# A change to a kernel

A Trainium2 kernel in raw Bass. Each change is traced through the code before it is run; then its result is given, and at the end why.

## The inputs

From the reference program:

~~~python
kernel_name = 'mk_adaln_d2_jaxref_r8_8f4403'
~~~

The reference program's inputs, by name, type and shape:

~~~text
L0_attn_x: float32 [2, 1024, 128]
L0_attn_w_qkv: float32 [384, 128]
L0_attn_w_proj: float32 [128, 128]
L0_attn_b_proj: float32 [128]
L0_attn_lambda_q1: float32 [4]
L0_attn_lambda_k1: float32 [4]
L0_attn_lambda_q2: float32 [4]
L0_attn_lambda_k2: float32 [4]
L0_attn_sub_norm_w: float32 [8]
L0_ffn_Wqkv: float32 [6, 128, 3072]
L0_ffn_q_scale: float32 [6, 64]
L0_ffn_k_scale: float32 [6, 64]
L0_ffn_Wo: float32 [6, 1024, 128]
L0_ffn_ln_g: float32 [6, 128]
L0_ffn_ln_b: float32 [6, 128]
L0_ffn_W1: float32 [6, 128, 682]
L0_ffn_b1: float32 [6, 682]
L0_ffn_W2: float32 [6, 341, 128]
L0_ffn_b2: float32 [6, 128]
L0_c: float32 [2, 128]
L0_wmod: float32 [128, 768]
L1_attn_Wq: float32 [128, 1024]
L1_attn_Wk: float32 [128, 1024]
L1_attn_Wv: float32 [128, 1024]
L1_attn_Wo: float32 [1024, 128]
L1_attn_bo: float32 [128]
L1_ffn_router_indices: int32 [256, 2]
L1_ffn_routing_weights: float32 [256, 8]
L1_ffn_gate_up_proj: float32 [8, 128, 256]
L1_ffn_gate_up_proj_bias: float32 [8, 256]
L1_ffn_down_proj: float32 [8, 128, 128]
L1_ffn_down_proj_bias: float32 [8, 128]
L1_c: float32 [2, 128]
L1_wmod: float32 [128, 768]
~~~

## The kernel

This version passes the check below. Parts that the changes do not touch are left out, as marked.

~~~python
from contextlib import ExitStack
import numpy as np
import concourse.bass as bass
from concourse import mybir
ALU = mybir.AluOpType
ACT = mybir.ActivationFunctionType
AX = mybir.AxisListType
F32 = mybir.dt.float32
BF16 = mybir.dt.bfloat16
I32 = mybir.dt.int32
ds = bass.ds
P = 128
D = 128
BATCHES, N = 2, 1024
# ... lines 15 to 17 left out
DEPTH = 6
HEADS_B, DH, W = 16, 64, 32
INNER = HEADS_B * DH
# ... lines 21 to 25 left out
GROUPS = BATCHES * N // GROUP
HEADS_A, HD_A = 16, 4
# ... lines 28 to 35 left out
TERMS = 6
# ... lines 37 to 49 left out
    half = np.arange(0, DH, 2, dtype=np.float32)
# ... lines 51 to 66 left out
    before = np.where(k >= a, 0.0, -1e30)
# ... lines 68 to 74 left out
def layer_norm(nc, tag, res, src, dst, scale, shift, groups, width, eps, update=None, staggered=False):
    mean_mat, ident = res["mean_mat"], res["ident"]
    chunks = width // P
    with nc.cleanup_on_exit(), ExitStack() as ctx:
        def sb(name, shape, dt=F32):
            return ctx.enter_context(nc.sbuf_tensor(tag + name, shape, dt))
        def sem(name):
            return nc.alloc_semaphore(tag + name)
# ... lines 83 to 131 left out
        def _(dve):
            for n, (at, batch) in enumerate(groups):
                if update is None:
                    dve.sem_inc(updated, 1)
                else:
                    other, gain = update
                    dve.scalar_tensor_tensor(out=src[:, at:at + width], in0=other[:, at:at + width], scalar=gain[:, batch:batch + 1],
                                             in1=src[:, at:at + width], op0=ALU.mult, op1=ALU.add).then_inc(updated, 1)
# ... lines 140 to 146 left out
            for n, (at, batch) in enumerate(groups):
# ... lines 148 to 154 left out
                dve.tensor_tensor(normed[n % 2][:], centred[n % 2][:], ps_spread[n % 2][:, 0:width], ALU.mult).then_inc(normed_ready, 1)
                dve.wait_ge(normed_ready, n + 1)
                if staggered:
                    dve.tensor_scalar(dst[0:64, at:at + width], normed[n % 2][0:64], scale[0:64, batch:batch + 1], shift[0:64, batch:batch + 1],
                                      ALU.mult, ALU.add)
                    dve.tensor_scalar(dst[64:P, at + 1:at + 1 + width], normed[n % 2][64:P], scale[64:P, batch:batch + 1], shift[64:P, batch:batch + 1],
                                      ALU.mult, ALU.add).then_inc(done, 1)
                else:
                    dve.tensor_scalar(dst[:, at:at + width], normed[n % 2][:], scale[:, batch:batch + 1], shift[:, batch:batch + 1],
                                      ALU.mult, ALU.add).then_inc(done, 1)
STATE_GROUPS = [(group_column(n), n // 2) for n in range(GROUPS)]
def load_and_modulate(nc, res, x_in, consts_in, c_in, wmod_in):
    x, ident, mod = res["x"], res["ident"], res["mod"]
    with nc.cleanup_on_exit(), ExitStack() as ctx:
        def sb(name, shape, dt=F32):
            return ctx.enter_context(nc.sbuf_tensor("p_" + name, shape, dt))
        def sem(name):
            return nc.alloc_semaphore("p_" + name)
# ... lines 173 to 238 left out
        def _(dve):
# ... lines 240 to 252 left out
            dve.tensor_scalar(negative[:], gates, -1.0, None, ALU.mult).then_inc(steps, 1)
            dve.tensor_scalar(sign[:], gates, 0.0, 2.0, ALU.is_ge, ALU.mult).then_inc(steps, 1)
# ... lines 255 to 260 left out
            dve.scalar_tensor_tensor(out=mod[:, :, 2::3, :], in0=sign[:], scalar=-1.0, in1=size[:], op0=ALU.add, op1=ALU.mult).then_inc(steps, 1)
def project_maps(nc, res, h, ins):
    ident = res["ident"]
    terms_q, terms_k, v_aug = res["terms_q"], res["terms_k"], res["v_aug"]
    with nc.cleanup_on_exit(), ExitStack() as ctx:
        def sb(name, shape, dt=F32):
            return ctx.enter_context(nc.sbuf_tensor("q_" + name, shape, dt))
        def sem(name):
            return nc.alloc_semaphore("q_" + name)
# ... lines 270 to 298 left out
        def _(sp):
            sp.dma_start(w_rows[:, 0:3, :], ins["L0_attn_w_qkv"].rearrange("(a p) n -> p a n", p=P)).then_inc(loaded, 16)
            sp.dma_start(w_rows[:, 3, :], ins["L0_attn_w_proj"]).then_inc(loaded, 16)
            for i, name in enumerate(("q1", "k1", "q2", "k2")):
                sp.dma_start(lam_in[:, i, :], ins["L0_attn_lambda_" + name].rearrange("(o n) -> o n", o=1).to_broadcast([P, HD_A])).then_inc(small_loaded, 16)
# ... lines 304 to 306 left out
            for i, (to, names) in enumerate(((terms_q, TERMS_Q), (terms_k, TERMS_K))):
                rows = to.rearrange("(b m) (d t) n -> t b (m d) n", b=BATCHES, t=TERMS)
# ... lines 309 to 311 left out
                for t, name in enumerate(names):
                    for b in range(BATCHES):
                        sp.dma_start(rows[t, b], split[name][i][:, b * N:b * N + N]).then_inc(terms_out, 16)
# ... lines 315 to 340 left out
        def _(act):
            for G in range(2 * GROUPS):
# ... lines 343 to 345 left out
                act.activation(split["hi"][i][:, cols], ps_qk[G % 2][:], ACT.Copy).then_inc(hi_ready, 1)
                act.wait_ge(rest_ready, G + 1)
                act.activation(split["mid"][i][:, cols], rest[G % 2][:], ACT.Copy).then_inc(mid_ready, 1)
            act.wait_ge(ones_set, 1)
            for n in range(GROUPS):
                act.wait_ge(v_ready, n + 1)
                act.activation(v_aug[:, 4 * n:4 * n + 4, :, 0:VD_A], ps_v[n % 2][:].rearrange("p c (h e) -> p c h e", e=VD_A), ACT.Copy).then_inc(v_held, 1)
# ... lines 353 to 355 left out
        def _(dve):
# ... lines 357 to 368 left out
            dve.tensor_tensor(lam_products[:], lam_in[:, 0::2, :], lam_in[:, 1::2, :], ALU.mult).then_inc(lam_steps, 1)
# ... lines 370 to 375 left out
            dve.tensor_scalar(res["w_proj"][:], ps_w[:, 3, :], norm_w[:, 0:1], (1.0 - LAMBDA_INIT) * SHRINK, ALU.mult, ALU.mult).then_inc(lam_steps, 1)
            gate = res["mod"][:, 0, 2, :]
            dve.tensor_scalar(res["gated_bias"][:], gate, res["proj_bias"][:, 0:1], None, ALU.mult).then_inc(lam_steps, 1)
def join_maps(nc, res):
    x, joined, head_mean, ident = res["x"], res["joined"], res["head_mean"], res["ident"]
    with nc.cleanup_on_exit(), ExitStack() as ctx:
        def sb(name, shape, dt=F32):
            return ctx.enter_context(nc.sbuf_tensor("j_" + name, shape, dt))
        def sem(name):
            return nc.alloc_semaphore("j_" + name)
# ... lines 386 to 426 left out
        def _(dve):
# ... lines 428 to 432 left out
            def join(n):
# ... lines 434 to 437 left out
                dve.tensor_tensor(mean[n % 2][:], joined[b][:, 0, :, lo:lo + GROUP], ps_inv[:], ALU.mult).then_inc(mean_ready, 1)
                dve.wait_ge(mean_ready, n + 1)
                dve.scalar_tensor_tensor(out=diff[n % 2][:], in0=mean[n % 2][:, 1], scalar=res["minus_lam"][:, 0:1], in1=mean[n % 2][:, 0],
                                         op0=ALU.mult, op1=ALU.add).then_inc(diff_ready, 1)
# ... lines 442 to 445 left out
            def keep(n):
# ... lines 447 to 451 left out
                dve.scalar_tensor_tensor(out=kept[n % 2][:], in0=ps_ms[:].unsqueeze(3).to_broadcast([P, CH, HEADS_A, VD_A]), scalar=OVERFLOW_A,
                                         in1=inv_rms[n % 2][:].unsqueeze(3).to_broadcast([P, CH, HEADS_A, VD_A]),
                                         op0=ALU.is_lt, op1=ALU.mult).then_inc(kept_ready, 1)
# ... lines 455 to 459 left out
            for n in range(GROUPS):
# ... lines 461 to 467 left out
                dve.tensor_tensor(normed[n % 2][:], diff[n % 2][:], ps_kept[:], ALU.mult).then_inc(normed_ready, 1)
# ... lines 469 to 472 left out
        def _(act):
            def widen(n):
# ... lines 475 to 477 left out
                act.activation(inv_wide[n % 2][:].rearrange("p s c h e -> p (s c h) e"),
                               inv[n % 2][:].rearrange("p s c h -> p (s c h)").unsqueeze(2).to_broadcast([P, 2 * CH * HEADS_A, VD_A]), ACT.Copy).then_inc(inv_widened, 1)
# ... lines 480 to 537 left out
def attention_maps(nc, res):
    terms_q, terms_k, v_aug, joined, ident = res["terms_q"], res["terms_k"], res["v_aug"], res["joined"], res["ident"]
    with nc.cleanup_on_exit(), ExitStack() as ctx:
        def sb(name, shape, dt=F32):
            return ctx.enter_context(nc.sbuf_tensor("a_" + name, shape, dt))
        def pb(name, shape, dt=F32):
            return ctx.enter_context(nc.psum_tensor("a_" + name, shape, dt))
        def sem(name):
            return nc.alloc_semaphore("a_" + name)
# ... lines 547 to 551 left out
        SLOTS = 18
# ... lines 553 to 581 left out
        def _(sp):
# ... lines 583 to 589 left out
            def rows(p):
# ... lines 591 to 598 left out
            def store(p):
                b, head = divmod(p, HEADS_A)
# ... lines 601 to 631 left out
        def _(act):
            def out_copy(p):
# ... lines 634 to 636 left out
                act.activation(outT[p % 2][:], ps_out[:], ACT.Copy).then_inc(out_held, 1)
            copied = 0
            for e in range(EXPS):
# ... lines 640 to 645 left out
                to, at = 512 * (first % SLOTS), 512 * (first % 3)
                act.activation(expT[:, to:to + 512 * size], ps_scoresT[:, at:at + 512 * size], ACT.Exp, scale=SCALE_A).then_inc(exp_ready, 1)
# ... lines 648 to 652 left out
        def _(pe):
# ... lines 654 to 681 left out
            def weigh(p, kt, part):
                b, head = divmod(p, HEADS_A)
# ... lines 684 to 741 left out
def local_blocks(nc, res, wts):
    y, z, ident, ident_b, mean_mat = res["y"], res["z"], res["ident"], res["ident_b"], res["mean_mat"]
    rope_base, band, inner_tile = res["rope_base"], res["band"], res["inner_tile"]
    PAIRS = HEADS_B // 2
    with nc.cleanup_on_exit(), ExitStack() as ctx:
        def sb(name, shape, dt=F32):
            return ctx.enter_context(nc.sbuf_tensor("b_" + name, shape, dt))
        def pb(name, shape, dt=F32):
            return ctx.enter_context(nc.psum_tensor("b_" + name, shape, dt))
        def sem(name):
            return nc.alloc_semaphore("b_" + name)
        w_qkv = sb("w_qkv", [P, 2 * 3 * INNER])
# ... lines 754 to 758 left out
        head_scale = sb("head_scale", [P, 4, DH])
        rope = sb("rope", [P, 2 * 4 * TILES_PER_BATCH, DH])
        xs = [sb(f"xs{i}", [P, P]) for i in range(2)]
        square_q = sb("square_q", [P, INNER])
        square_k = sb("square_k", [P, INNER])
        rot_q = sb("rot_q", [P, HEADS_B, DH])
        rot_k = sb("rot_k", [P, HEADS_B, DH])
        turned_q = sb("turned_q", [P, HEADS_B, DH])
        turned_k = sb("turned_k", [P, HEADS_B, DH])
        norm2 = sb("norm2", [P, 2 * HEADS_B])
        unused = sb("unused", [P, 1])
        norm = sb("norm", [P, 2 * HEADS_B])
        floored = sb("floored", [P, 2 * HEADS_B])
        inv_norm = sb("inv_norm", [P, 2 * HEADS_B])
# ... lines 773 to 784 stand in the diff
        sd = sb("sd", [P, GROUP // P])
        inv_sd = sb("inv_sd", [P, GROUP // P])
        scaled = sb("scaled", [P, GROUP])
        xn = sb("xn", [P, 2, GROUP])
        gelu = sb("gelu", [P, 3, GROUP])
        gated = sb("gated", [P, 3, GROUP])
        psQ = pb("psQ", [P, INNER])
        psK = pb("psK", [P, INNER])
        psS = pb("psS", [P, INNER])
        psD = [pb(f"psD{i}", [P, 512]) for i in range(2)]
        ps_gate = [psQ[:, 0:512], psQ[:, 512:1024], psK[:, 0:512]]
        ps_up = [psK[:, 512:1024], psS[:, 0:512], psS[:, 512:1024]]
        ps_norm = [psS[:, 512:1024], psD[1][:]]
        ps_y = [psD[0][:], psK[:, 0:512]]
        zeroed = sem("zeroed")
# ... lines 800 to 803 left out
        rope_ready = sem("rope_ready")
        xs_ready = sem("xs_ready")
        q_ready = sem("q_ready")
# ... lines 807 to 813 stand in the diff
        norm_ready = sem("norm_ready")
        floored_ready = sem("floored_ready")
        inv_norm_ready = sem("inv_norm_ready")
# ... lines 817 to 821 left out
        unit_k_ready = sem("unit_k_ready")
# ... lines 823 to 828 left out
        max_ready = sem("max_ready")
        shifted_ready = sem("shifted_ready")
        exp_ready = sem("exp_ready")
# ... lines 832 to 838 stand in the diff
        z_ready = sem("z_ready")
        mean_ready = sem("mean_ready")
        centred_ready = sem("centred_ready")
# ... lines 842 to 855 left out
        LAST = DEPTH - 1
        TABLES = 4 * T8
        def tile_at(b, s, lag):
            return (b * T8 + s - lag) % TILES if isinstance(s, int) else b * T8 + s - lag
        def column(t):
            return t * P + t // T8 + 1
        def first_half(l, b):
            return isinstance(l, int) and l == 0 and b == 0
        def stream(eng, step, middle=None, mlp=None):
# ... lines 865 to 886 left out
            step(DEPTH, 0, 1, 1, (2,), (LAST, 1, DEPTH * TILES))
            if mlp:
                mlp(LAST, 1, DEPTH * TILES, DEPTH * TILES)
        block = ctx.enter_context(nc.Block())
        @block.sync
        def _(sp):
            def load_qkv(l, slot):
                at = slot * 3 * INNER
                sp.dma_start(w_qkv[:, ds(at, 3 * INNER)], wts["Wqkv"][ds(l, 1)].rearrange("o p n -> p (o n)")).then_inc(w_qkv_in, 16)
            def load_o(l):
                sp.dma_start(w_o[:], wts["Wo"][ds(l, 1)].rearrange("o (c p) n -> p (o c) n", p=P)).then_inc(w_o_in, 16)
            def load_scales(l):
                for i, name in ((0, "q_scale"), (2, "k_scale")):
                    row = wts[name][ds(l, 1)]
                    sp.dma_start(head_scale[:, i, :], row.to_broadcast([P, DH])).then_inc(scales_in, 16)
                    sp.dma_start(head_scale[:, i + 1, 0:DH // 2], row[:, DH // 2:DH].to_broadcast([P, DH // 2])).then_inc(scales_in, 16)
                    sp.dma_start(head_scale[:, i + 1, DH // 2:DH], row[:, 0:DH // 2].to_broadcast([P, DH // 2])).then_inc(scales_in, 16)
# ... lines 904 to 913 left out
                for i, name in enumerate(("ln_g", "ln_b", "b2")):
                    sp.dma_start(vecs[:, i:i + 1], wts[name][ds(l, 1)].rearrange("o p -> p o")).then_inc(w_mlp_in, 16)
            def step(l, b, s, par, lags, ahead=None):
# ... lines 917 to 924 stand in the diff
                start = isinstance(l, int) and l == 0
                if not start:
                    sp.wait_ge(wo_ready, TILES * l)
# ... lines 928 to 930 left out
                else:
                    sp.wait_ge(rope_ready, 4)
                if not (isinstance(l, int) and l == LAST):
# ... lines 934 to 940 left out
        @block.gpsimd
        def _(pool):
            pool.memset(kT[0][:], 0.0).then_inc(zeroed, 1)
# ... lines 944 to 953 stand in the diff
                pool.wait_ge(scales_in, 16 * 6 * (l + 1))
                for i in range(4):
                    pool.tensor_tensor(rope[:, ds(l % 2 * TABLES + i * T8, T8), :], rope_base[:, i],
                                       head_scale[:, i:i + 1, :].to_broadcast([P, T8, DH]), ALU.mult).then_inc(rope_ready, 1)
            def middle(l, b):
                if b == 1 and not (isinstance(l, int) and l == LAST):
                    tables(l + 1)
            def step(l, b, s, par, lags, ahead=None):
# ... lines 962 to 965 left out
                def unit(rot, turned, added, ready, used, lo):
                    pool.wait_ge(added, T + 1)
                    pool.wait_ge(inv_norm_ready, T + 1)
# ... lines 969 to 974 stand in the diff
                    if not isinstance(s, int):
                        pool.wait_ge(y_ready, GROUPS * l + 2 * b)
                    elif 2 in lags:
# ... lines 978 to 981 left out
                if 1 in lags:
                    pool.wait_ge(inv_sum_ready, T)
                    pool.tensor_tensor(probs[:].rearrange("p h c k -> p h (c k)"), probs[:].rearrange("p h c k -> p h (c k)"),
                                       inv_sum[:].unsqueeze(2).to_broadcast([P, HEADS_B, 2 * W]), ALU.mult).then_inc(probs_ready, 1)
                if 0 in lags:
                    add(rot_k, turned_k, parts_k_ready, sum_k_ready)
                    unit(rot_k, turned_k, sum_k_ready, unit_k_ready, kT_half, HEADS_B)
            tokens_of(0, 0)
            tables(0)
# ... lines 991 to 997 stand in the diff
                act.wait_ge(var_ready, G)
                act.activation(square_z[:], centred[:], ACT.Square).then_inc(square_z_ready, 1)
            def norm_end(l, b, n):
# ... lines 1001 to 1005 left out
            def step(l, b, s, par, lags, ahead=None):
                T = l * TILES + b * T8 + s
                if 1 in lags:
                    act.wait_ge(scores_ready, T - 1)
                    act.wait_ge(kT_held, 4 * (T - 1))
                    act.activation(kT[1 - par][:, :, :, 0:W].rearrange("p a s k -> p (a s) k"),
                                   kT[par][:, :, :, P:P + W].rearrange("p a s k -> p (a s) k"),
                                   ACT.Copy, scale=inner_tile[:, ds(tile_at(b, s, 1), 1)]).then_inc(kT_old, 1)
# ... lines 1014 to 1019 stand in the diff
                    act.activation(square_q[:], psQ[:], ACT.Square).then_inc(square_q_ready, 1)
                if 1 in lags:
                    for half in range(2):
                        act.wait_ge(kT_half, 2 * (T - 1) + half + 1)
                        for side in range(2):
                            rows = slice(64 * side, 64 * side + 64)
                            act.activation(kT[1 - par][rows, 4 * half:4 * half + 4, side, W:W + P],
                                           psD[half][rows, :].rearrange("p (a b) -> p a b", b=P), ACT.Copy).then_inc(kT_held, 1)
# ... lines 1028 to 1033 left out
                def out_copy(half):
                    act.wait_ge(wo_ready, T - 2)
                    act.wait_ge(out_half, 2 * (T - 2) + half + 1)
                    act.activation(outT[:, 4 * half:4 * half + 4, :].rearrange("p a b -> p (a b)"), psD[half][:], ACT.Copy).then_inc(outT_held, 1)
# ... lines 1038 to 1041 left out
                if 1 in lags:
                    act.wait_ge(shifted_ready, T)
                    act.activation(probs[:], probs[:], ACT.Exp, scale=QK_SCALE).then_inc(exp_ready, 1)
                if 2 in lags:
                    out_copy(1)
                if ahead:
                    act.wait_ge(w_mlp_in, 16 * 13 * (ahead[0] + 1))
                    norm_start(ahead[0], ahead[1], 0)
# ... lines 1050 to 1056 stand in the diff
                if ahead:
                    norm_end(ahead[0], ahead[1], 0)
            def mlp(l, b, begun, ended):
# ... lines 1060 to 1065 left out
                    if n == 0:
                        norm_start(l, b, 1)
                        norm_end(l, b, 1)
# ... lines 1069 to 1075 stand in the diff
                pe.matmul(ps_norm[n], mean_mat[:], z[:, at:at + GROUP], start=True, stop=True).then_inc(mean_ready, 1)
            def variance(l, b, n):
                G = l * GROUPS + 2 * b + n
# ... lines 1079 to 1083 left out
            def spread(l, b, n):
                pe.wait_ge(inv_sd_ready, l * GROUPS + 2 * b + n + 1)
                for c in range(GROUP // P):
                    last_mm = pe.matmul(ps_norm[n][:, P * c:P * c + P], inv_sd[:, c:c + 1].to_broadcast([P, P]), ident[:], start=True, stop=True)
                last_mm.then_inc(spread_ready, 1)
            def step(l, b, s, par, lags, ahead=None):
                T = l * TILES + b * T8 + s
                if isinstance(s, int) and s == 0 and b == 0 and 0 in lags:
                    pe.wait_ge(w_qkv_in, 16 * (l + 1))
                w_at = l % 2 * 3 * INNER
                def turn(src, unit, held, done):
                    pe.wait_ge(unit, T)
                    for half in range(2):
                        if held is not None:
                            pe.wait_ge(held, 2 * (T - 1) + half + 1)
                        for pair in range(4 * half, 4 * half + 4):
                            last_mm = pe.transpose(psD[half][:, P * (pair % 4):P * (pair % 4) + P],
                                                   src[:, 2 * pair:2 * pair + 2, :].rearrange("p a b -> p (a b)"), ident[:])
# ... lines 1102 to 1109 left out
                if 1 in lags:
                    pe.wait_ge(v_held, 2 * T)
                    if not isinstance(s, int) and not first_half(l, b):
                        pe.wait_ge(y_ready, GROUPS * l + 2 * b - 1)
                    turn(rot_q, unit_q_ready, None, qT_half)
                if 0 in lags:
                    pe.wait_ge(xs_ready, T + 1)
                    project(psQ, q_ready, parts_q_ready, square_q_ready, 0)
                    if 2 in lags:
                        pe.wait_ge(y_ready, GROUPS * l + 2 * b - (2 if isinstance(s, int) else 0))
                    project(psK, k_ready, parts_k_ready, square_k_ready, INNER)
                if 1 in lags:
                    turn(rot_k, unit_k_ready, qT_held, kT_half)
                if 1 in lags:
                    if 2 in lags:
                        pe.wait_ge(z_ready, T - 2)
                    for half in range(2):
                        pe.matmul(psS[:, 512 * half:512 * half + 512].rearrange("p (a b) -> p a b", b=2 * W), ident_b[:],
                                  band[:, ds(tile_at(b, s, 1), 1), :].to_broadcast([P, 8, 2 * W]), start=True, stop=False, skip_group_check=True)
                    pe.wait_ge(qT_held, 2 * T)
                    pe.wait_ge(kT_old, T)
                    for half in range(2):
                        pe.wait_ge(kT_held, 4 * (T - 1) + 2 * half + 2)
                        for pair in range(4 * half, 4 * half + 4):
                            for j in range(P // W):
                                last_mm = pe.matmul(psS[W * j:W * j + W, P * pair:P * pair + P].rearrange("p (a b) -> p a b", b=2 * W),
                                                    qT[:, pair, W * j:W * j + W],
                                                    kT[1 - par][:, pair, :, W * j:W * j + 2 * W],
                                                    start=False, stop=True, skip_group_check=True)
# ... lines 1139 to 1146 stand in the diff
                        pe.wait_ge(outT_held, 2 * (T - 2))
                    for half in range(2):
                        for pair in range(4 * half, 4 * half + 4):
# ... lines 1150 to 1158 stand in the diff
                    if 1 in lags:
                        pe.wait_ge(shifted_ready, T)
                    mean(ahead[0], ahead[1], 0, ahead[2] - T8 // 2)
                if 0 in lags:
                    for half in range(2):
# ... lines 1164 to 1167 left out
                        pe.matmul(psD[half][:], xs[par][:], w_qkv[:, ds(w_at + 2 * INNER + 512 * half, 512)],
# ... lines 1169 to 1171 left out
                if 2 in lags:
                    if not isinstance(s, int):
# ... lines 1174 to 1179 left out
                    for pair in range(PAIRS):
                        last_mm = pe.matmul(psS[:, 0:P], w_o[:, pair, :], outT[:, pair, :], start=(pair == 0), stop=(pair == PAIRS - 1))
# ... lines 1182 to 1213 left out
                        if c == 0 and n == 0:
                            spread(l, b, 1)
                    last_mm.then_inc(mlp_ready, 1)
# ... lines 1217 to 1223 stand in the diff
                dve.wait_ge(mean_ready, G + 1)
                dve.wait_ge(scaled_ready, G)
                dve.wait_ge(square_z_ready, G)
# ... lines 1227 to 1232 left out
            def scale(l, b, n):
# ... lines 1234 to 1236 left out
                dve.scalar_tensor_tensor(out=scaled[:], in0=centred[:], scalar=vecs[:, 0:1], in1=ps_norm[n], op0=ALU.mult, op1=ALU.mult).then_inc(scaled_ready, 1)
            def step(l, b, s, par, lags, ahead=None):
                T = l * TILES + b * T8 + s
                def rotary_cos(ps, rot, parts, halfT, tab):
                    dve.wait_ge(halfT, 2 * T)
                    dve.tensor_tensor(rot[:], ps[:].rearrange("p (h d) -> p h d", d=DH),
                                      rope[:, ds(l % 2 * TABLES + tab * T8 + s, 1), :].to_broadcast([P, HEADS_B, DH]), ALU.mult).then_inc(parts, 1)
                def rotary_sin(ps, turned, parts, tab):
                    swapped = ps[:].rearrange("p (h s d) -> p h s d", s=2, d=DH // 2)[:, :, ::-1, :]
                    table = rope[:, ds(l % 2 * TABLES + (tab + 1) * T8 + s, 1), :].to_broadcast([P, HEADS_B, DH]).rearrange("p h (s d) -> p h s d", s=2)
                    dve.tensor_tensor(turned[:].rearrange("p h (s d) -> p h s d", s=2), swapped, table, ALU.mult).then_inc(parts, 1)
                def squared_norm(squares, squared, lo):
                    dve.wait_ge(squared, T + 1)
                    dve.tensor_reduce(norm2[:, lo:lo + HEADS_B], squares[:].rearrange("p (h d) -> p h d", d=DH), AX.X, ALU.add).then_inc(norm2_ready, 1)
                if isinstance(s, int) and s == 0 and b == 0 and 0 in lags:
                    dve.wait_ge(rope_ready, 4 * (l + 1))
# ... lines 1253 to 1262 left out
                if 0 in lags:
# ... lines 1264 to 1266 left out
                    dve.wait_ge(unit_k_ready, T)
                    dve.reciprocal(inv_norm[:], floored[:]).then_inc(inv_norm_ready, 1)
                if 1 in lags:
                    dve.wait_ge(max_ready, T)
                    if 2 in lags:
                        dve.wait_ge(probsT_ready, 4 * (T - 1))
                    rows = probs[:].rearrange("p h c k -> p h (c k)")
                    dve.tensor_tensor(rows, scores, row_max[:].unsqueeze(2).to_broadcast([P, HEADS_B, 2 * W]), ALU.subtract).then_inc(shifted_ready, 1)
# ... lines 1275 to 1279 left out
                if 1 in lags:
                    dve.wait_ge(exp_ready, T)
                    dve.tensor_reduce(row_sum[:], rows, AX.X, ALU.add).then_inc(sum_ready, 1)
                    dve.wait_ge(sum_ready, T)
                    if 2 in lags:
                        dve.wait_ge(probs_ready, T - 1)
# ... lines 1286 to 1292 left out
                    dve.tensor_tensor(z[64:P, ds(at + 1, P)], y[64:P, ds(at + 1, P)], psS[64:P, 0:P], ALU.add).then_inc(z_ready, 1)
                if ahead:
                    add_projection()
                    invert(ahead[0], ahead[1], 0)
# ... lines 1297 to 1306 stand in the diff
                    scale(ahead[0], ahead[1], 0)
                if 2 in lags and not ahead:
                    add_projection()
            def mlp(l, b, begun, ended):
                for n in range(2):
# ... lines 1312 to 1315 left out
                    for c, (lo, size) in enumerate(CHUNKS):
                        dve.wait_ge(up_ready, 3 * G + c + 1)
                        dve.wait_ge(gelu_ready, 3 * G + c + 1)
                        dve.scalar_tensor_tensor(out=gated[0:size, c, :], in0=ps_up[c][0:size, :], scalar=bias_1[0:size, c:c + 1],
                                                 in1=gelu[0:size, c, :], op0=ALU.add, op1=ALU.mult).then_inc(gated_ready, 1)
# ... lines 1321 to 1325 left out
                    to = at if isinstance(l, int) and l == LAST else at + 1
                    dve.scalar_tensor_tensor(out=y[0:64, at:at + GROUP], in0=ps_y[n][0:64], scalar=vecs[0:64, 2:3], in1=z[0:64, at:at + GROUP],
                                             op0=ALU.add, op1=ALU.add)
                    dve.scalar_tensor_tensor(out=y[64:P, to:to + GROUP], in0=ps_y[n][64:P], scalar=vecs[64:P, 2:3], in1=z[64:P, at + 1:at + 1 + GROUP],
                                             op0=ALU.add, op1=ALU.add).then_inc(y_ready, 1)
            stream(dve, step, None, mlp)
def linear_attention(nc, res, h, wts, before):
    x, ident, causal, mod = res["x"], res["ident"], res["causal"], res["mod"]
    PAIRS = HEADS_C // 2
    AUG = DH + 1
    with nc.cleanup_on_exit(), ExitStack() as ctx:
        def sb(name, shape, dt=F32):
            return ctx.enter_context(nc.sbuf_tensor("c_" + name, shape, dt))
        def pb(name, shape, dt=F32):
            return ctx.enter_context(nc.psum_tensor("c_" + name, shape, dt))
        def sem(name):
            return nc.alloc_semaphore("c_" + name)
# ... lines 1343 to 1361 left out
        with nc.Block() as loads:
            @loads.sync
            def _(sp):
                for i, (to, name) in enumerate(((w_q, "L1_attn_Wq"), (w_k, "L1_attn_Wk"), (w_v, "L1_attn_Wv"))):
                    sp.dma_start(to[:], wts[name]).then_inc(loaded[i], 16)
# ... lines 1367 to 1422 left out
        def _(pe):
            def step(eng, turn, par, lags, steady):
                g = 2 * turn + par
                prev = 1 - par
                for j in range(4):
                    if 1 in lags:
# ... lines 1429 to 1433 left out
                        for i in range(4):
                            pair, side = 2 * j + i // 2, i % 2
# ... lines 1436 to 1478 left out
                if 1 in lags:
# ... lines 1480 to 1482 left out
                    for half in range(2):
                        eng.wait_ge(attn_ready, 4 * (g - 1) + 3 + half)
                        for head in range(8):
                            pair, side = divmod(head, 2)
# ... lines 1487 to 1499 left out
        def _(act):
            act.wait_ge(ones_set, 2)
            def step(eng, turn, par, lags, steady):
                g = 2 * turn + par
                for j in range(4):
                    if 0 in lags and j == 3:
                        if steady:
                            eng.wait_ge(state_ready, 2 * (g - 1))
                        for half in range(2):
                            eng.wait_ge(proj_ready, 8 * g + 7 + half)
                            eng.activation(v[par][:, 8 * half:8 * half + 8, 0:DH], ps_proj[half][:].rearrange("p (h e) -> p h e", e=DH), ACT.Copy).then_inc(v_held, 1)
                    if 2 in lags:
                        eng.wait_ge(turned, 4 * (g - 2) + j + 1)
                        eng.wait_ge(wo_ready, g - 2)
                        eng.activation(attnT[:, 2 * j:2 * j + 2, :].rearrange("p a b -> p (a b)"), ps_turn[:], ACT.Copy).then_inc(attnT_held, 1)
# ... lines 1515 to 1521 left out
        def _(dve):
            dve.wait_ge(bias_in, 16)
            dve.tensor_scalar(gated_bias[:], mod[:, 1, 2, :], bias_o[:, 0:1], None, ALU.mult).then_inc(bias_ready, 1)
            dve.wait_ge(cleared, 4)
            def normalise(eng, T, j, par):
                eng.wait_ge(out_ready, 4 * T + j + 1)
                sums = ps_out[j % 2][:, 0:4 * AUG].rearrange("p (h e) -> p h e", e=AUG)
                eng.reciprocal(inv[j % 2][:], sums[:, :, DH]).then_inc(inv_ready, 1)
                eng.wait_ge(inv_ready, 4 * T + j + 1)
                eng.tensor_tensor(attn[par][:, 4 * j:4 * j + 4, :], sums[:, :, 0:DH],
                                  inv[j % 2][:].unsqueeze(2).to_broadcast([P, 4, DH]), ALU.mult).then_inc(attn_ready, 1)
            def step(eng, turn, par, lags, steady):
# ... lines 1534 to 1540 left out
                for j in range(4):
                    if 1 in lags:
# ... lines 1543 to 1545 left out
                        eng.tensor_tensor(products[j % 2][:], ps_products[j % 2][:], causal[:].unsqueeze(1).to_broadcast([P, 4, P]), ALU.mult).then_inc(masked, 1)
# ... lines 1547 to 1550 left out
                    if 0 in lags and j < 3:
# ... lines 1552 to 1557 left out
                        for half in range(2):
# ... lines 1559 to 1562 left out
                            elif j == 1:
                                for side in range(2):
                                    rows = slice(DH * side, DH * side + DH)
# ... lines 1566 to 1569 left out
                if 1 in lags:
                    normalise(eng, T, 3, prev)
                    for half in range(2):
                        eng.wait_ge(state_ready, 2 * T + half + 1)
                        for side in range(2):
                            rows = slice(DH * side, DH * side + DH)
                            to = state[prev][rows, 4 * half:4 * half + 4, side, :]
                            eng.tensor_tensor(to, to, ps_out[half][rows, 0:4 * AUG].rearrange("p (a e) -> p a e", e=AUG), ALU.add).then_inc(state_added, 1)
            peeled(step)(dve)
def experts(nc, res, h, wts, before):
# ... lines 1580 to 1582 left out
    with nc.cleanup_on_exit(), ExitStack() as ctx:
        def sb(name, shape, dt=F32):
            return ctx.enter_context(nc.sbuf_tensor("d_" + name, shape, dt))
        def pb(name, shape, dt=F32):
            return ctx.enter_context(nc.psum_tensor("d_" + name, shape, dt))
        def sem(name):
            return nc.alloc_semaphore("d_" + name)
# ... lines 1590 to 1643 left out
        def _(pool):
            for e in range(EXPERTS):
                pool.memset(numbers[:, e:e + 1], float(e)).then_inc(numbers_set, 1)
            for e in range(EXPERTS):
# ... lines 1648 to 1652 left out
                pool.tensor_tensor(inter[s][:], up1[s][:], weighted[s][:], ALU.mult).then_inc(inter_ready, 1)
# ... lines 1654 to 1695 left out
        def _(dve):
# ... lines 1697 to 1701 left out
            for k in range(TOP_K):
                for c in range(PARTS):
                    dve.scalar_tensor_tensor(out=picked[:, c, k, :], in0=numbers[:], scalar=chosen[:, c, k:k + 1], in1=router[:, c, :],
                                             op0=ALU.is_equal, op1=ALU.mult).then_inc(router_steps, 1)
# ... lines 1706 to 1711 left out
            for e in range(EXPERTS):
# ... lines 1713 to 1728 left out
                dve.scalar_tensor_tensor(out=weighted[s][:], in0=silu[s][:], scalar=1.0 / ALPHA, in1=ps_weight[s][:],
                                         op0=ALU.mult, op1=ALU.mult).then_inc(weighted_ready, 1)
            dve.wait_ge(out_ready, EXPERTS)
            dve.scalar_tensor_tensor(out=x[:, tokens], in0=ps_out[:], scalar=res["mod"][:, 1, 5, 0:1], in1=x[:, tokens],
                                     op0=ALU.mult, op1=ALU.add).then_inc(x_ready, 1)
def store(nc, res, out):
    x, ident = res["x"], res["ident"]
    with nc.cleanup_on_exit(), ExitStack() as ctx:
        rows = [ctx.enter_context(nc.sbuf_tensor(f"o_rows{n}", [P, 4, D], F32)) for n in range(GROUPS)]
# ... lines 1738 to 1750 left out
        def _(dve):
            for n in range(GROUPS):
                dve.wait_ge(turned, n + 1)
                dve.tensor_copy(rows[n][:], ps_rows[n][:]).then_inc(held, 1)
        @block.sync
        def _(sp):
            for n in range(GROUPS):
                b, lo = n // 2, (n % 2) * GROUP
                sp.wait_ge(held, n + 1)
                sp.dma_start(out[b, lo:lo + GROUP, :].rearrange("(c p) d -> p c d", p=P), rows[n][:]).then_inc(sent, 16)
            sp.wait_ge(sent, 16 * GROUPS)
def build(nc, ins, consts, out):
    terms_q = nc.dram_tensor("terms_q", [MAPS, HD_A * TERMS, N], BF16).ap()
    terms_k = nc.dram_tensor("terms_k", [MAPS, HD_A * TERMS, N], BF16).ap()
    with ExitStack() as ctx:
        def sb(name, shape, dt=F32):
            return ctx.enter_context(nc.sbuf_tensor(name, shape, dt))
# ... lines 1768 to 1779 left out
        with ExitStack() as inner:
            def sb_a(name, shape, dt=F32):
                return inner.enter_context(nc.sbuf_tensor(name, shape, dt))
# ... lines 1783 to 1808 left out
    same = np.kron(np.eye(HEADS_A), np.ones((VD_A, VD_A)))
# ... lines 1810 to 1831 left out
~~~

## The check

Each version is built for the chip and then run in the instruction-level simulator with its race detector on. The run must end, and the outputs must be finite and agree with the reference within bounds. A version can fail by a data race, a semaphore race, a deadlock, NaN or inf, wrong values, a read of memory that it has not written, or a refusal by the build. The simulator fills memory that was never written with NaN and refuses most reads of bytes that still belong to an earlier tile.

## Change 1, to the kernel above

~~~diff
--- before.py
+++ after.py
@@ -773,12 +773,15 @@
         qT = sb("qT", [P, PAIRS, P])
         kT = [sb(f"kT{i}", [P, PAIRS, 2, W + P]) for i in range(2)]
         v = [sb(f"v{i}", [P, INNER]) for i in range(2)]
-        v_back = [sb(f"v_back{i}", [P, INNER]) for i in range(2)]
+        v_edge = [sb(f"v_edge{i}", [P, INNER]) for i in range(2)]
         probs = sb("probs", [P, HEADS_B, 2, W])
         row_max = sb("row_max", [P, HEADS_B])
         row_sum = sb("row_sum", [P, HEADS_B])
         inv_sum = sb("inv_sum", [P, HEADS_B])
-        probsT = sb("probsT", [P, 2, HEADS_B, P])
+        packed = sb("packed", [P, HEADS_B, W])
+        probsT = sb("probsT", [P, HEADS_B, P])
+        edgeT = sb("edgeT", [P, HEADS_B, W])
+        ones = sb("ones", [P, HEADS_B])
         outT = sb("outT", [P, PAIRS, P])
         centred = sb("centred", [P, GROUP])
         square_z = sb("square_z", [P, GROUP])
@@ -807,7 +810,7 @@
         k_ready = sem("k_ready")
         v_half = sem("v_half")
         v_held = sem("v_held")
-        v_back_in = sem("v_back_in")
+        v_edge_in = sem("v_edge_in")
         square_q_ready = sem("square_q_ready")
         square_k_ready = sem("square_k_ready")
         norm2_ready = sem("norm2_ready")
@@ -832,7 +835,10 @@
         sum_ready = sem("sum_ready")
         inv_sum_ready = sem("inv_sum_ready")
         probs_ready = sem("probs_ready")
+        packed_ready = sem("packed_ready")
         probsT_ready = sem("probsT_ready")
+        low_back_ready = sem("low_back_ready")
+        high_back_ready = sem("high_back_ready")
         out_half = sem("out_half")
         outT_held = sem("outT_held")
         wo_ready = sem("wo_ready")
@@ -917,8 +923,7 @@
                 if 0 in lags:
                     T = l * TILES + b * T8 + s
                     sp.wait_ge(v_held, 2 * T + 2)
-                    sp.dma_start(v_back[par][W:P, :], v[par][0:P - W, :]).then_inc(v_back_in, 16)
-                    sp.dma_start(v_back[par][0:W, :], v[1 - par][P - W:P, :]).then_inc(v_back_in, 16)
+                    sp.dma_start(v_edge[par][P - W:P, :], v[1 - par][P - W:P, :]).then_inc(v_edge_in, 16)
             def middle(l, b):
                 if b == 1:
                     return
@@ -944,10 +949,14 @@
             pool.memset(kT[1][:], 0.0).then_inc(zeroed, 1)
             pool.memset(v[1][:], 0.0).then_inc(zeroed, 1)
             pool.memset(probsT[:], 0.0).then_inc(zeroed, 1)
-            pool.wait_ge(zeroed, 4)
+            pool.memset(edgeT[:], 0.0).then_inc(zeroed, 1)
+            pool.memset(ones[:], 1.0).then_inc(zeroed, 1)
+            for i in range(2):
+                pool.memset(v_edge[i][:], 0.0).then_inc(zeroed, 1)
+            pool.wait_ge(zeroed, 8)
             for b in range(BATCHES):
                 pool.memset(y[64:P, column(b * T8):column(b * T8) + 1], 0.0).then_inc(zeroed, 1)
-            pool.wait_ge(zeroed, 6)
+            pool.wait_ge(zeroed, 10)
             def tokens_of(t, par):
                 pool.tensor_copy(xs[par][:], y[:, ds(column(t), P)]).then_inc(xs_ready, 1)
             def tables(l):
@@ -969,6 +978,21 @@
                     pool.wait_ge(used, 2 * T)
                     pool.tensor_tensor(rot[:], turned[:], inv_norm[:, lo:lo + HEADS_B].unsqueeze(2).to_broadcast([P, HEADS_B, DH]),
                                        ALU.mult).then_inc(ready, 1)
+                if 2 in lags:
+                    pool.wait_ge(out_half, 2 * (T - 2))
+                    pool.wait_ge(packed_ready, T - 1)
+                    if 0 in lags:
+                        after_tables = b == 1 and not isinstance(s, int) and not (isinstance(l, int) and l == LAST)
+                        pool.wait_ge(rope_ready, 4 * (l + 2) if after_tables else 4 * (l + 1))
+                    if 1 in lags:
+                        pool.wait_ge(unit_k_ready, T)
+                    else:
+                        pool.wait_ge(probs_ready, T - 1)
+                    for j in (2, 3):
+                        rows = slice(W * j, W * j + W)
+                        pool.tensor_tensor(probsT[W * j - W:W * j, :, rows], packed[rows], ones[rows].unsqueeze(2).to_broadcast([W, HEADS_B, W]),
+                                           ALU.mult).then_inc(high_back_ready, 1)
+                        pool.wait_ge(high_back_ready, 2 * (T - 2) + j - 1)
                 if 0 in lags:
                     if 1 in lags:
                         pool.wait_ge(v_half, 2 * T)
@@ -991,7 +1015,7 @@
             stream(pool, step, middle)
         @block.scalar
         def _(act):
-            act.wait_ge(zeroed, 4)
+            act.wait_ge(zeroed, 10)
             def norm_start(l, b, n):
                 G = l * GROUPS + 2 * b + n
                 act.wait_ge(centred_ready, G + 1)
@@ -1014,6 +1038,11 @@
                     for half in range(2):
                         act.wait_ge(qT_half, 2 * (T - 1) + half + 1)
                         act.activation(qT[:, 4 * half:4 * half + 4, :].rearrange("p a b -> p (a b)"), psD[half][:], ACT.Copy).then_inc(qT_held, 1)
+                if 2 in lags:
+                    act.wait_ge(packed_ready, T - 1)
+                    act.wait_ge(out_half, 2 * (T - 2))
+                    act.activation(edgeT[P - W:P], packed[0:W], ACT.Copy).then_inc(low_back_ready, 1)
+                    act.activation(probsT[0:W, :, W:2 * W], packed[W:2 * W], ACT.Copy).then_inc(low_back_ready, 1)
                 if 0 in lags:
                     act.wait_ge(q_ready, T + 1)
                     act.wait_ge(norm2_ready, 2 * T)
@@ -1050,7 +1079,7 @@
                 if 0 in lags:
                     if 2 in lags:
                         act.wait_ge(out_half, 2 * T - 2)
-                    act.wait_ge(v_back_in, 32 * T)
+                    act.wait_ge(v_edge_in, 16 * T)
                     for half in range(2):
                         act.wait_ge(v_half, 2 * T + half + 1)
                         act.activation(v[par][:, 512 * half:512 * half + 512], psD[half][:], ACT.Copy).then_inc(v_held, 1)
@@ -1069,7 +1098,7 @@
             stream(act, step, None, mlp)
         @block.tensor
         def _(pe):
-            pe.wait_ge(zeroed, 4)
+            pe.wait_ge(zeroed, 10)
             def mean(l, b, n, ended):
                 at = group_column(2 * b + n)
                 pe.wait_ge(z_ready, ended)
@@ -1139,8 +1168,10 @@
                     last_mm.then_inc(scores_ready, 1)
                 if 2 in lags:
                     pe.wait_ge(probsT_ready, 4 * (T - 1))
+                    pe.wait_ge(low_back_ready, 2 * (T - 1))
+                    pe.wait_ge(high_back_ready, 2 * (T - 1))
                     pe.wait_ge(v_held, 2 * (T - 1))
-                    pe.wait_ge(v_back_in, 32 * (T - 1))
+                    pe.wait_ge(v_edge_in, 16 * (T - 1))
                     if 1 in lags:
                         pe.wait_ge(kT_held, 4 * T)
                     else:
@@ -1150,9 +1181,16 @@
                             for side in range(2):
                                 head = 2 * pair + side
                                 rows = slice(64 * side, 64 * side + 64)
-                                to = psD[half][rows, P * (pair % 4):P * (pair % 4) + P]
-                                pe.matmul(to, v[par][:, DH * head:DH * head + DH], probsT[:, 1, head, :], start=True, stop=False)
-                                last_mm = pe.matmul(to, v_back[par][:, DH * head:DH * head + DH], probsT[:, 0, head, :], start=False, stop=True)
+                                at = P * (pair % 4)
+                                pe.matmul(psD[half][rows, at:at + P], v[par][:, DH * head:DH * head + DH], probsT[:, head, :],
+                                          start=(pair % 4 == 0), stop=False, skip_group_check=True)
+                        for pair in range(4 * half, 4 * half + 4):
+                            for side in range(2):
+                                head = 2 * pair + side
+                                rows = slice(64 * side, 64 * side + 64)
+                                at = P * (pair % 4)
+                                last_mm = pe.matmul(psD[half][rows, at:at + W], v_edge[par][:, DH * head:DH * head + DH], edgeT[:, head, :],
+                                                    start=False, stop=True, skip_group_check=True)
                         last_mm.then_inc(out_half, 1)
                 if ahead:
                     pe.wait_ge(w_mlp_in, 16 * 13 * (ahead[0] + 1))
@@ -1217,7 +1255,7 @@
             stream(pe, step, None, mlp)
         @block.vector
         def _(dve):
-            dve.wait_ge(zeroed, 4)
+            dve.wait_ge(zeroed, 10)
             def centre(l, b, n):
                 G = l * GROUPS + 2 * b + n
                 at = group_column(2 * b + n)
@@ -1297,10 +1335,13 @@
                 if 1 in lags:
                     dve.wait_ge(probs_ready, T)
                     if 2 in lags:
+                        dve.wait_ge(low_back_ready, 2 * (T - 1))
+                        dve.wait_ge(high_back_ready, 2 * (T - 1))
                         dve.wait_ge(out_half, 2 * (T - 1))
+                    dve.transpose(packed[:], probs[:, :, 0, :]).then_inc(packed_ready, 1)
                     for j in range(P // W):
                         rows = slice(W * j, W * j + W)
-                        dve.transpose(probsT[rows, :, :, rows].rearrange("p c h q -> p h c q"), probs[rows]).then_inc(probsT_ready, 1)
+                        dve.transpose(probsT[rows, :, rows], probs[rows, :, 1, :]).then_inc(probsT_ready, 1)
                         if j == 0 and ahead:
                             scale(ahead[0], ahead[1], 0)
                 elif ahead:
~~~

### Trace

1. The hunks, in order.
- Buffers: `v_back` becomes `v_edge`; `probsT` shrinks to `[P, HEADS_B, P]`; `packed`, `edgeT` and `ones` are new.
- Semaphores: `v_back_in` becomes `v_edge_in`; `packed_ready`, `low_back_ready` and `high_back_ready` are new.
- SP: one DMA per tile in place of two, into `v_edge[par][P - W:P]`.
- Pool start: four more memsets; `zeroed` goes to 8, then 10; ScalarE, PE and DVE wait for 10.
- Pool step: two multiplies move `packed` blocks 2 and 3 into `probsT`.
- ScalarE: two copies, of block 0 into `edgeT` and block 1 into `probsT`; the wait on `v_edge_in` becomes `16 * T`.
- PE: three changed or added waits; the output matmuls use `start=(pair % 4 == 0)` per bank `psD[half]`, then add edge matmuls.
- DVE: two waits, one transpose into `packed`, four narrower transposes into `probsT`.

2. Space. `probsT` drops from 2*16*128*4 = 16384 to 8192 bytes per partition; `packed` and `edgeT` add 2048 each and `ones` 64. The total falls.

3. `zeroed`. The memsets are kT[0], kT[1], v[1], probsT (4), edgeT, ones (6), two v_edge (8), two y columns (10). Pool waits for nothing from other engines here, so 10 is reached. The first DMA into `v_edge` waits `v_held, 2 * T + 2`, which ScalarE raises only after `act.wait_ge(zeroed, 10)`. The memsets precede it.

4. Is the arithmetic the same? `packed[32j+k, h, q]` equals `probs[32j+q, h, 0, k]`, since VectorE transposes 32×32 blocks separately. Queries of window j look back to keys of window j-1.
- j=0: `edgeT[P - W:P]` against rows 96..127 of the preceding tile, which `v_edge[par][P - W:P, :]` takes from `v[1 - par]`.
- j=1: `probsT[0:W, :, W:2 * W]` takes `packed[W:2 * W]`.
- j=2: `probsT[32:64, :, 64:96]` takes `packed[64:96]`; j=3: `probsT[64:96, :, 96:128]` takes `packed[96:128]`.
- Own window: `probsT[rows, :, rows]` takes `probs[rows, :, 1, :]`.
The edge product lands in query columns `at:at + W`, which is j=0. Every other block stays at the memset zero, and rows 0..95 of `v_edge` and `edgeT` stay zero. The result matches the old sum.

5. PSUM bits. Does a start clear a partial sum still needed? In half 0, pair 0 side 0 starts on partitions 0..63 (quadrants 0, 1) and side 1 on 64..127 (quadrants 2, 3). The Trainium skill, "PSUM — Partial Sum Buffer", says such a start clears the whole bank's bits over the quadrants written, and that a later matmul without it overwrites where the bit is clear. Pairs 1, 2, 3 therefore overwrite columns 128..511. Edge matmuls come after all eight and accumulate where bits are set. No start follows within the half, so nothing is lost. Columns 32..127 of each pair never get `stop=True`; the same page says the last flag has no effect, and `skip_group_check=True` is given.

6. `v_edge_in`. Tile T adds 16. ScalarE writes `v[par]` of tile T after `v_edge_in, 16 * T`, so the DMAs of tiles 0..T-1 have landed; DMA T needs `v_held, 2 * T + 2` and cannot contribute. At step T, PE waits `16 * (T - 1)`, for tiles 0..T-2. Could early increments from DMA T-1 fill this? DMA T-1 follows `v_held, 2 * T`, whose ScalarE writes waited for 16*(T-1) already. The count is unambiguous.
Overwrite of `v_edge[par]` at tile T: the v write waits `out_half, 2 * T - 2`, so tile T-2's matmuls have finished reading. This closes.

7. `packed`, with T=2, 3 and 95. DVE at step T writes tile T-1, making `packed_ready` = T. At step 1 it reaches 1. At step 2 ScalarE and Pool wait for T-1 = 1 and raise `low_back_ready` and `high_back_ready` to 2 each. DVE at step 2 waits for 2*(T-1) = 2 on both, so tile 0's readers are finished before tile 1 overwrites `packed`. At T=3 the values are 4; at T=95 they are 188, with `packed_ready` at 94 for the readers. Each count has one incrementing engine.
Pool's inner waits are 2*(T-2)+1 and +2, which are its own two increments.

8. `probsT` and `edgeT` reuse. ScalarE and Pool wait `out_half, 2 * (T - 2)`, covering tile T-3's matmuls, before writing tile T-2. DVE waits `out_half, 2 * (T - 1)` before writing tile T-1 diagonals. PE waits for all three producers: 4*(T-1), 2*(T-1), 2*(T-1). DVE diagonals may run beside Pool's block: partitions 32..63, columns 32..63 against 64..95 for each head. The bytes are disjoint though interleaved along the partition.

9. `probs`. Its next overwrite on DVE waits `probsT_ready, 4 * (T - 1)`. The `packed` transpose has no wait of its own there. It precedes the four transposes on VectorE, whose queue the Trainium skill's PSUM page calls strict FIFO. The VectorE page says the next operation does not start until the pipe empties, except for an unheld one. Further, `low_back_ready` at 2*(T-1) needs `packed_ready` T-1, but it is waited on after the overwrite. Does anything earlier order it? At step T, PE's score matmuls need `kT_held` through 4*T - 2; ScalarE raises those after its `packed_ready, T - 1` wait in the same step, since the new copies precede the kT copies. The score chain leads to `max_ready, T`, which DVE awaits before the subtraction; the exact link is left out, but `scores_ready` stands at its head. This gives an order by completion.

10. Deadlock. Pool at the head of step T needs `packed_ready, T - 1` and `out_half, 2 * (T - 2)`, both step T-1 work. DVE's step T-1 transpose needs `probs_ready` and `high_back_ready` from Pool step T-1, already behind Pool. PE at step T-1 needs `high_back_ready, 2 * (T - 2)`, raised early in Pool step T-1. ScalarE's copies likewise look back one step. No cycle appears.
The wait `unit_k_ready, T` is Pool's last increment of step T-1. In the drain with lags (2,), `probs_ready, T - 1` was raised one step earlier.

11. `rope_ready`. `tables(0)` gives 4; `middle` with b=1 adds 4. For b=1 and a symbolic s the wait is 4*(l+2), satisfiable only if `middle` runs before that loop. The lines of `stream` are left out. Printed waits treat integer s as the early tiles: `GROUPS * l + 2 * b - (2 if isinstance(s, int) else 0)`, which fits a middle between the early tiles and the loop. For the last layer the wait is 4*(l+1), and no new table is made. It stays a small risk.

12. Operand legality. ScalarE moves 32 partitions 0→96 and 32→0. Pool has both inputs on one quadrant and writes another (64→32, 96→64), all in SBUF. All starts are quadrant multiples. The Trainium skill says Pool cores serve their own 16 partitions for ordinary elementwise work and does not say that a shifted output is refused. The producer of `packed` is another engine and is waited on, so no unsynchronised cross-core read arises.

13. Weighing. No certain fault is found. The riskiest new access is Pool's write of `probsT` blocks beside DVE and PE; it is closed by `pool.wait_ge(out_half, 2 * (T - 2))` and `pe.wait_ge(high_back_ready, 2 * (T - 1))`. The remaining doubts are the unseen position of `middle` and Pool's shifted output. The forecast is a pass.

Verdict before the run: it passes the check (chance of passing: 77 in 100).

### Result

The version passed the check. It also gave the right result on a Trainium2 chip.

## Why change 1 passed

A near version failed with a data race:

~~~text
RaceCondition: Serialization hazard (Pool instruction with Q7 core 4 reading SBUF partitions 64-79 then Pool instruction with Q7 core 0 reading SBUF partitions 64-79): the earlier instruction is Pool instruction #44 and engine Pool is only synchronized with Pool instructions through #43 when the current instruction issues; two Q7 cores both reading, or both writing, the same 16 SBUF partitions at the same time can corrupt data and hang the Pool engine (seen on trn2 hardware). Make the Pool engine wait for the earlier instruction's completion before it issues the current one.
Earlier instruction:
[cut]
~~~

From that version to this one (the hunks that bear on the fault; 5 others are left out):

~~~diff
--- before.py
+++ after.py
@@ -980,7 +982,16 @@
                     pool.wait_ge(out_half, 2 * (T - 2))
                     pool.wait_ge(packed_ready, T - 1)
+                    if 0 in lags:
+                        after_tables = b == 1 and not isinstance(s, int) and not (isinstance(l, int) and l == LAST)
+                        pool.wait_ge(rope_ready, 4 * (l + 2) if after_tables else 4 * (l + 1))
+                    if 1 in lags:
+                        pool.wait_ge(unit_k_ready, T)
+                    else:
+                        pool.wait_ge(probs_ready, T - 1)
                     for j in (2, 3):
                         rows = slice(W * j, W * j + W)
-                        pool.tensor_copy(probsT[W * j - W:W * j, :, rows], packed[rows]).then_inc(high_back_ready, 1)
+                        pool.tensor_tensor(probsT[W * j - W:W * j, :, rows], packed[rows], ones[rows].unsqueeze(2).to_broadcast([W, HEADS_B, W]),
+                                           ALU.mult).then_inc(high_back_ready, 1)
+                        pool.wait_ge(high_back_ready, 2 * (T - 2) + j - 1)
                 if 0 in lags:
                     if 1 in lags:
~~~

The weakest place is the Pool read `packed[rows]` for `j` = 2. Settled rule: a Pool instruction's cores are counted from its operand's start partition, so core 0 reads partitions 64-79, which core 4 reads in an instruction starting at 0. Reads of those partitions by two different Q7 cores must not overlap; the message states this rule.

The near version had only `pool.wait_ge(out_half, 2 * (T - 2))` and `pool.wait_ge(packed_ready, T - 1)`, neither of which covered the preceding Pool work. Its message names core 4, then core 0, on 64-79, with Pool synchronized only through #43 when #44 was needed. #44 is not identified; likely a full-width multiply ending the preceding step.

This version waits for Pool's own earlier work: `pool.wait_ge(unit_k_ready, T)`, or `pool.wait_ge(probs_ready, T - 1)` in the drain, with `rope_ready` covering `tables`. The inner `pool.wait_ge(high_back_ready, 2 * (T - 2) + j - 1)` finishes each shifted multiply before the next Pool instruction. The near diff also turns `tensor_copy` into a multiply by `ones`; no run separates that from the waits.

The trace in hindsight. The forecast was right, but the deciding hazard was missed.

Step 12 weighed it with a false reason: "The producer of `packed` is another engine and is waited on, so no unsynchronised cross-core read arises." The hazard is between two Pool readers; the start partition gives core 0 partitions 64-79. The self-waits close it. Steps 7, 10 and 11 counted those waits correctly but only for order and deadlock.

Step 9: "need `kT_held` through 4*T - 2" is false: `4 * (T - 1) + 2 * half + 2` with `half` = 1 gives 4*T. The ordering argument survives.

Step 13's closing lines order `probsT` but not the Pool cores.

Steps 9 and 11 rested on left-out lines. The pass settles their doubts for these runs, and the shifted Pool output is accepted.

To carry over. When a change adds a Pool compute instruction whose operand starts at a partition other than 0, count its cores from that start and require a completion wait or an explicit drain between it and each other Pool instruction in which a different core also reads, or also writes, the same 16 partitions.
